# A change to a kernel

A Trainium2 kernel in raw Bass. Each change is traced through the code before it is run; then its result is given, and at the end why.

## The inputs

From the reference program:

~~~python
kernel_name = 'mk_vit_tower_cls_d2_tok_img1024_r4_52c7d8'
~~~

The reference program's inputs, by name, type and shape:

~~~text
x: float32 [16, 3, 96, 96]
cls_tok: float32 [1, 1, 256]
L0_tok_W_lin: float32 [256, 768]
L0_tok_b_lin: float32 [256]
L0_tok_class_token: float32 [1, 1, 256]
L0_tok_position_embeddings: float32 [1, 37, 256]
L0_attn_Wq: float32 [256, 1024]
L0_attn_Wk: float32 [256, 1024]
L0_attn_Wv: float32 [256, 1024]
L0_attn_Wg: float32 [256, 1024]
L0_attn_Wa: float32 [256, 16]
L0_attn_ba: float32 [16]
L0_attn_Wo: float32 [1024, 256]
L0_attn_gn_w: float32 [1024]
L0_attn_gn_b: float32 [1024]
L0_ffn_w_q: float32 [256, 512]
L0_ffn_w_k: float32 [256, 512]
L0_ffn_w_gate: float32 [256, 64]
L0_ffn_value_experts: float32 [8, 8, 256, 64]
L0_ffn_output_experts: float32 [8, 8, 64, 256]
L1_attn_key: float32 [512, 2, 256]
L1_attn_value: float32 [512, 2, 256]
L1_attn_mag_q: float32 []
L1_attn_dir_q: float32 [256, 256]
L1_attn_A_q: float32 [8, 256]
L1_attn_B_q: float32 [256, 8]
L1_attn_bias_q: float32 [256]
L1_attn_mag_v: float32 []
L1_attn_dir_v: float32 [256, 256]
L1_attn_A_v: float32 [8, 256]
L1_attn_B_v: float32 [256, 8]
L1_attn_bias_v: float32 [256]
L1_attn_k_w: float32 [256, 256]
L1_attn_k_b: float32 [256]
L1_attn_out_w: float32 [256, 256]
L1_attn_out_b: float32 [256]
L1_ffn_choice_w: float32 [8, 256]
L1_ffn_w1: float32 [8, 256, 512]
L1_ffn_w2: float32 [8, 512, 256]
~~~

## The kernel

This version passes the check below. Parts that the changes do not touch are left out, as marked.

~~~python
from contextlib import ExitStack
import numpy as np
import concourse.bass as bass
from concourse import mybir
F32 = mybir.dt.float32
F32R = mybir.dt.float32r
BF16 = mybir.dt.bfloat16
I32 = mybir.dt.int32
ALU = mybir.AluOpType
ACT = mybir.ActivationFunctionType
AXX = mybir.AxisListType.X
B, S, D = 16, 38, 256
T = B * S
HB, HT = B // 2, T // 2
# ... lines 15 to 17 left out
GMAX = 114
# ... lines 19 to 24 left out
E3, F3, CAP = 8, 512, S * 2 // 8
RC = 64
# ... lines 27 to 41 left out
CST = dict(ident=(0, 128), gn_block=(128, 128), ones=(256, 128), neg_upto=(384, 128), head_sel=(512, H0),
           pos_of=(530, S), image_of=(568, 6 * 8), iota=(664, CAP), desc=(673, E0))
NCST = 681
CSB = dict(ident=(0, 128), unseen_at=(128, 128), unseen=(256, 2 * GMAX + 76), causal=(560, 4 * GMAX),
           causal2=(1016, 4 * 76), same_pos=(1320, 512), other_image=(1832, 128), select=(1960, 4096))
PAD = 64 - S
NCSB = 6056
def psum_order():
    out = []
    add = lambda reader, *name: out.append((name, reader))
    halves = (0, 1)
    def norm(n):
        for hf in halves:
            add("dve", "mean", n, hf)
            add("dve", "meansq", n, hf)
    for hf in halves:
# ... lines 58 to 87 left out
    for hf in halves:
# ... lines 89 to 97 left out
        for hf in halves:
            add("act", "sel", j, hf)
    def value(j):
        for hf in halves:
# ... lines 102 to 105 left out
    for hf in halves:
# ... lines 107 to 155 left out
    for qd in range(4):
        add("dve", "pv2", qd)
    add("dve", "route")
    add("dve", "meansq3")
    add("act", "x_tok", 0)
    add("act", "x_tok", 1)
# ... lines 162 to 167 stand in the diff
        add("act", "scatter_t", hf)
    for e in range(E3 + 1):
        if e < E3:
            for f2 in range(2):
                add("act", "hid", e, f2)
        if e >= 1:
# ... lines 174 to 220 left out
def build(nc, io):
    with ExitStack() as ctx:
        def sem(name):
            return ctx.enter_context(nc.semaphore(name))
# ... lines 225 to 253 left out
        small_w = sb("small_w", [128, 128 + KC * WC + 4 * 512 + KC * RC])
        ident = cst[:, 0:128]
# ... lines 256 to 258 left out
        def constb(name):
            o, n = CSB[name]
            return csb[:, o:o + n]
# ... lines 262 to 276 left out
        cut = Cut(small_w)
# ... lines 278 to 281 left out
        choice3 = cut(KC * RC, "p (k n) -> p k n", k=KC)
        cut = Cut(region_x)
# ... lines 284 to 287 left out
        cut = Cut(region_x)
# ... lines 289 to 294 left out
        def by_group(piece):
            return (piece[:, 0:4 * GMAX], piece[:, 4 * GMAX:8 * GMAX], piece[:, 8 * GMAX:8 * GMAX + 4 * 76])
        head_sel = [a[:, 2 * T:2 * T + 8 * 128].rearrange("p (h j) -> p h j", h=8) for a in (act_hi, act_lo)]
        decay = by_group(cut(1216))
        att = by_group(cut(1216))
# ... lines 300 to 308 left out
        cut = Cut(region_x)
        q1, k1 = ([cut(T) for _ in range(2)] for _ in range(2))
        prob1 = [by_group(cut(1216)) for _ in range(2)]
        onehot_rows = region_x[0:64, cut.at:cut.at + T]
        ohwork = region_x[:, cut.at + T:cut.at + T + 384].rearrange("p (g n) -> p g n", g=6)
        prob1t = by_group(cut(1216))
# ... lines 315 to 325 left out
        cut = Cut(region_x)
# ... lines 327 to 334 left out
        cut = Cut(region_x)
        probs = cut(6 * E3, "p (g n) -> p g n", g=6)
        pwork = cut(6 * E3, "p (g n) -> p g n", g=6)
        psum3 = cut(6, "p (g n) -> p g n", g=6)
        pspread = cut(6 * 64, "p (g n) -> p g n", g=6)
        cut(6 * 64)
        pt = cut(2 * GMAX)
        x_space = cut(2 * S * S)
        ptt = cut(256)
        pick_space = region_x[:, cut.at:cut.at + 4 * 512]
        pick = cut(B * E3 * CAP)
        pickw = cut(B * E3 * CAP)
        y_tok = cut(B * D, "p (b n) -> p b n", b=B)
        x_tok = y_tok.rearrange("p b n -> p (b n)")[:, 0:6 * D].rearrange("p (g n) -> p g n", g=6)
        y_t = cut(KC * B * E3 * CAP, "p (k b e c) -> p k b e c", k=KC, b=B, e=E3)
        scatter_t = cut(T + PAD)
# ... lines 351 to 357 stand in the diff
        assert cut.at <= NX
        x_in = x_space[:, 0:KC * E3 * B * CAP].rearrange("p (k e b c) -> p k e b c", k=KC, e=E3, b=B)
        w_mlp = [cut(PIECE) for _ in range(3)] + [raw[:, i, :] for i in range(RAW)]
        assert cut.at <= NX
        onehot_hbm = nc.dram_tensor("onehot_rows", (64, T), F32, kind="Internal").ap()
        second = [(half[:, 0, 0:512], half[:, 0, 512:1024], half[:, 1, 0:512]) for half in (w_hi, w_lo)]
# ... lines 364 to 368 left out
        ring_all, ring = banks("ring", RING)
# ... lines 370 to 386 left out
        tiles_filled = sem("tiles_filled")
        act_evac = sem("act_evac")
        dve_evac = sem("dve_evac")
# ... lines 390 to 446 left out
        exp3_done = sem("exp3_done")
        shifted3 = sem("shifted3")
        spread_done = sem("spread_done")
        rank_done = sem("rank_done")
        pick_done = sem("pick_done")
        pickw_done = sem("pickw_done")
        stored = sem("stored")
        gout_hi_done = sem("gout_hi_done")
        ninth_set = sem("ninth_set")
        offset3_done = sem("offset3_done")
        warm_done = sem("warm_done")
        mean_done = sem("mean_done")
        res_filled = sem("res_filled")
        res_done = sem("res_done")
        def filled(*name):
            return FILL_NO[name] + 1
        def evacuated(*name):
            return READ_NO[name][1]
        def bank(*name):
            if name in IN_ACC:
                return four[IN_ACC[name]]
            return ring[TILE_NO[name] % RING]
# ... lines 469 to 488 left out
        def _(sp):
# ... lines 490 to 500 left out
            def load_mask(j):
# ... lines 502 to 504 left out
                for par in range(2):
                    row = (2 * c + par) * E0 + e
                    sp.dma_start(chosen[j % MASKS][64 * par:64 * par + 64, :],
                                 onehot_hbm[row:row + 1, :].to_broadcast([64, T])).then_inc(chosen_loaded[j % MASKS], 16)
# ... lines 509 to 533 left out
            for m in range(2 * E3):
# ... lines 535 to 547 left out
        def _(pe):
            mm = nc.tensor.matmul
            next_tile = [0]
            def open_tile(*name):
                assert PSUM_TILES[next_tile[0]][0] == name, (PSUM_TILES[next_tile[0]], name)
                next_tile[0] += 1
                if name in IN_ACC:
                    return four[IN_ACC[name]]
                n = TILE_NO[name]
                if n >= RING:
                    before_it, reader = RING_TILES[n - RING]
                    if reader == "act":
                        pe.wait_ge(act_evac, evacuated(*before_it))
                    else:
                        pe.wait_ge(dve_evac, evacuated(*before_it))
                return ring[n % RING]
            def keep_busy(count, tile=None, numbers=None):
                left, right = numbers or (constb("ident"), constb("select")[:, 0:512])
# ... lines 566 to 568 left out
            def norm(n):
                if n == 0:
                    pe.wait_ge(mean_done, 1)
                for hf in range(2):
# ... lines 573 to 581 left out
                    p = open_tile("mean", n, hf)
# ... lines 583 to 590 left out
                    p = open_tile("meansq", n, hf)
# ... lines 592 to 600 left out
            def project(name, w, rhs, n_out=1):
                p = open_tile(*name)
# ... lines 603 to 659 left out
            def weighted0(l):
                pe.wait_ge(dve_evac, evacuated("v0", l // 4, 5))
                pe.wait_ge(dve_evac, evacuated("score0", l, 3))
                for hf in range(2):
                    p = open_tile("pv0", l, hf)
                    for gi, (t0, r) in enumerate(GRP):
                        for par in range(2):
                            if t0 // HT == hf:
# ... lines 668 to 671 left out
                                last = mm(p[64 * par:64 * par + 64, t0 - hf * HT:t0 - hf * HT + r],
                                          v0[l // 4][0:r, gi, hd:hd + 64], a[0:r, o:o + r],
                                          start=(l < C0 - 1 or gi in (0, 2)), stop=True,
                                          skip_group_check=True)
# ... lines 676 to 750 left out
            for hf in range(2):
                pe.wait_ge(gsq_done, l + hf + 1)
                mm(bank("pv0", l, hf)[:, 0:HT].rearrange("p (b s) -> p b s", s=S), const("gn_block"),
                   gsum[:, HB * hf:HB * hf + HB].unsqueeze(2).to_broadcast([128, HB, S]),
                   start=False, stop=True, skip_group_check=True).then_inc(centred, 1)
# ... lines 756 to 779 left out
            def score1(c, small):
# ... lines 781 to 788 left out
                for x, (t0, r) in enumerate(groups):
                    for par in range(2):
                        last = mm(p[par][0:r, x * r:(x + 1) * r], q1[c % 2][64 * par:64 * par + 64, t0:t0 + r],
                                  k1[c % 2][64 * par:64 * par + 64, t0:t0 + r], start=False, stop=True,
                                  skip_group_check=True)
# ... lines 794 to 869 left out
            for c in range(-1, C1):
                for e in range(E0):
# ... lines 872 to 894 left out
                    if c == 0 and e >= 4:
# ... lines 896 to 898 left out
                        p = open_tile("dora", w, kc)
                        mm(p[:, 0:D], lora[:, (2 * w) * D + kc * 128:(2 * w) * D + (kc + 1) * 128],
                           lora[:, (2 * w + 1) * D:(2 * w + 2) * D], start=True, stop=True).then_inc(tiles_filled, 1)
                    if c == 1 and e == 5:
                        pe.wait_ge(dora_sq, 4)
                        p = open_tile("fro")
                        pe.wait_ge(loaded["choice"], 16)
                        for kc in range(KC):
                            mm(p[:, 16:16 + E3], mean_set[:, :], choice3[:, kc, 0:E3], start=(kc == 0), stop=(kc == KC - 1))
# ... lines 908 to 923 left out
            def project2nd(mc, run):
                t0, n = RUN2[run]
                tiles = [(open_tile("q2", mc, run)[:, 0:n], wq2_hl), (open_tile("k2", mc, run)[:, 0:n], wk2_hl)]
# ... lines 927 to 937 left out
            def scores2(mc, j0):
                pe.wait_ge(act_evac, evacuated("k2", mc, 1))
                pe.wait_ge(dve_evac, evacuated("q2", mc, 1))
                p = [open_tile("score2", mc, j) for j in (j0, j0 + 1)]
                for i in range(2):
                    mm(p[i][:, 0:320], constb("ident"), constb("same_pos")[:, 0:320], start=True, stop=True)
                for quad in range(QUADS):
                    qd, sg = quad % 4, quad // 4
                    for i in range(2):
                        rows2 = slice(32 * (j0 + i), 32 * (j0 + i) + 32)
                        last = mm(p[i][32 * qd:32 * qd + 32, 64 * sg:64 * sg + 64],
                                  q2[rows2, mc, 32 * quad:32 * quad + 32],
                                  kpair[rows2, mc, quad].rearrange("p e t -> p (e t)"),
                                  start=False, stop=True, skip_group_check=True)
# ... lines 952 to 961 left out
            def values2(g):
                pe.wait_ge(dve_evac, evacuated("score2", 0, 1 if g < 2 else 3))
                p = open_tile("v2", g)
# ... lines 965 to 984 left out
            p = [open_tile("pv2", qd) for qd in range(4)]
            for _ in range(FILL2):
                mm(p[0][:, 320:512], constb("ident"), constb("select")[:, 0:192], start=True, stop=True)
# ... lines 988 to 1004 left out
            def residual(k):
                for p in range(2):
                    for kc in range(KC):
                        for t in range(2):
                            b = 4 * k + 2 * p + t
                            at = kc * T + b * S
# ... lines 1011 to 1016 stand in the diff
                for gi in BY_HALF[3 * hf:3 * hf + 3]:
                    t0, n = GRP[gi]
                    for kc in range(KC):
                        last = mm(route[0:n, gi * RC:(gi + 1) * RC], h[:, kc, t0:t0 + n], choice3[:, kc, :],
                                  start=(kc == 0), stop=(kc == KC - 1))
            last.then_inc(tiles_filled, 1)
            for hf in range(2):
                pe.wait_ge(squared, 6 + hf + 1)
                for gi in BY_HALF[3 * hf:3 * hf + 3]:
                    t0, n = GRP[gi]
                    for kc in range(KC):
                        last = mm(meansq[0:n, gi * RC:(gi + 1) * RC], sq[:, hf, kc, t0 - hf * HT:t0 - hf * HT + n],
                                  mean_set[:, 0:RC], start=(kc == 0), stop=(kc == KC - 1))
            last.then_inc(tiles_filled, 1)
            def tokens_of(g2):
                p = open_tile("x_tok", g2)
                for i in range(2):
                    t0, r = GRP[2 * g2 + i]
                    for kc in range(KC):
                        last = nc.tensor.transpose(p[0:r, i * D + kc * 128:i * D + (kc + 1) * 128],
                                                   h[:, kc, t0:t0 + r], ident)
# ... lines 1038 to 1041 left out
            p = open_tile("probs_t")
            pe.wait_ge(spread_done, 1)
            for gi, (_, r) in enumerate(GRP):
                for x in range(BLOCKS[gi]):
                    at = 32 * (FIRST_BLOCK[gi] + x)
                    last = mm(p[at:at + 32, 0:S], pspread[0:r, gi, 32 * x:32 * x + 32], const("pos_of")[0:r, :],
                              start=(gi in (0, 2) or x == 1), stop=(gi > 3 or gi in (1, 3) and x == 0))
            last.then_inc(tiles_filled, 1)
# ... lines 1050 to 1068 stand in the diff
                for kc in range(KC):
                    last = mm(p[:, kc * n:(kc + 1) * n], x_tok[0:r, g, kc * 128:(kc + 1) * 128],
                              pick[0:r, at:at + n], start=True, stop=True)
                last.then_inc(tiles_filled, 1)
            residual(3)
            pe.wait_ge(pickw_done, 1)
            for hf in range(2):
                p = open_tile("scatter_t", hf)
# ... lines 1077 to 1085 left out
            for e in range(E3 + 1):
                if e < E3:
                    m = 2 * e
                    pe.wait_ge(mlp_loaded[m % 6], 16 * (m // 6 + 1))
                    for f2 in range(2):
                        p = open_tile("hid", e, f2)
# ... lines 1092 to 1097 left out
                if e >= 1:
# ... lines 1099 to 1101 left out
                    p = open_tile("y", e - 1)
# ... lines 1103 to 1108 left out
            pe.wait_ge(dve_evac, evacuated("y", E3 - 1))
            def tokens(b2):
                p = open_tile("y_tok", b2)
                for i in range(2):
                    for kc in range(KC):
                        b = 2 * b2 + i
                        last = nc.tensor.transpose(p[0:72, i * D + kc * 128:i * D + (kc + 1) * 128],
                                                   y_t[:, kc, b, :, :].rearrange("p e c -> p (e c)"), ident)
                last.then_inc(tiles_filled, 1)
            def scattered(b2):
                pe.wait_ge(act_evac, evacuated("y_tok", b2))
                k, p = b2 // 2, b2 % 2
                for t in range(2):
                    b = 2 * b2 + t
                    last = mm(four[k][64 * t:64 * t + 64, D * p:D * p + D], scatter_t[0:72, b * S:b * S + 64],
                              y_tok[0:72, b, :], start=False, stop=True, skip_group_check=True)
# ... lines 1125 to 1134 left out
        def _(act):
# ... lines 1136 to 1146 left out
            def norm(n):
                if n != 1:
                    nc.scalar.preload_act_table_set("natural_log_exp_and_others")
                def squares(hf):
# ... lines 1151 to 1159 left out
                    if n:
                        act.wait_ge(tiles_filled, filled("meansq", n - 1, hf))
# ... lines 1162 to 1169 left out
                def root(hf, step):
# ... lines 1171 to 1173 left out
                    A(rstd[:, hf], log_var[:, hf], ACT.Exp, scale=-0.5).then_inc(rstd_done, 1)
# ... lines 1175 to 1200 left out
            for x in range(2):
                A(head_sel[x][0:64], const("head_sel")[0:64, 8 * x:8 * x + 8].unsqueeze(2).to_broadcast([64, 8, 128]),
                  ACT.Copy)
            act.wait_ge(loaded["csb"], 16)
            for x in range(2):
                A(head_sel[x][64:128], constb("unseen_at")[64:128, :].unsqueeze(1).to_broadcast([64, 8, 128]),
                  ACT.Copy)
                last = A(cum_t[64:128, x * HT:(x + 1) * HT], constb("unseen")[64:128, :], ACT.Copy)
# ... lines 1209 to 1283 left out
            def rstd_of(l):
# ... lines 1285 to 1288 left out
                A(gstd[l % 2], gstd[l % 2], ACT.Exp, scale=-0.5).then_inc(last_rstd_done, 1)
# ... lines 1290 to 1314 left out
            def exponential(c, i):
                pr = part1(prob1[c % 2], i)
                act.wait_ge(dve_evac, evacuated("score1", c, i))
                A(pr, pr, ACT.Exp, scale=64 ** -0.5).then_inc(exp1_done, 1)
# ... lines 1319 to 1406 left out
            def exponentials2(i):
                act.wait_ge(dve_evac, evacuated("score2", i // 4, i % 4 + 1))
                two = prob2_all[:, 320 * i:320 * i + 640]
                A(two, two, ACT.Exp, scale=HD2 ** -0.5).then_inc(exp2_done, 2)
# ... lines 1411 to 1433 left out
            for hf in range(2):
                act.wait_ge(out2_added, 2 * hf + 2)
                act.wait_ge(tiles_filled, filled("meansq", 2, hf))
                A(sq[:, hf], h[:, :, hf * HT:(hf + 1) * HT], ACT.Square).then_inc(squared, 1)
            act.wait_ge(var_done, 7)
            A(rstd3[0:GMAX], var3[0:GMAX], ACT.Ln).then_inc(act_step, 1)
            stepped[0] += 1
# ... lines 1441 to 1449 stand in the diff
                act.wait_ge(tiles_filled, filled("x_tok", g // 2))
                last = A(x_tok[0:r, g, :], bank("x_tok", g // 2)[0:r, D * (g % 2):D * (g % 2) + D], ACT.Identity,
                         bias=offset3[0:r, g:g + 1], scale=rstd3[0:r, g:g + 1])
                if g % 2:
                    last.then_inc(act_evac, 1)
# ... lines 1455 to 1459 left out
            for e in range(E3):
# ... lines 1461 to 1472 left out
        def _(dve):
            V = nc.vector
            stepped = [0]
            def settle(ins):
                ins.then_inc(dve_step, 1)
                stepped[0] += 1
                dve.wait_ge(dve_step, stepped[0])
            def norm(n, position_major=False):
# ... lines 1481 to 1485 left out
                for hf in range(2):
# ... lines 1487 to 1489 left out
                    V.tensor_tensor(hc[:, hf], h[:, :, hf * HT:(hf + 1) * HT],
                                    bank("mean", n, hf)[:, 0:HT].unsqueeze(1).to_broadcast([128, KC, HT]),
                                    ALU.subtract).then_inc(dve_evac, 1)
                    dve.wait_ge(tiles_filled, filled("meansq", n, hf))
                    v = log_var[:, hf]
                    V.tensor_tensor(v, bank("meansq", n, hf)[:, 0:HT], v, ALU.subtract).then_inc(dve_evac, 1)
                    dve.wait_ge(dve_evac, evacuated("meansq", n, hf))
                    V.tensor_scalar(v, v, 0.0, EPS, ALU.max, ALU.add).then_inc(var_done, 1)
                for hf in range(2):
                    dve.wait_ge(rstd_done, 2 * n + hf + 1)
                    dve.wait_ge(dve_evac, evacuated("mean", n, hf))
                    if position_major:
                        for kc in range(KC):
                            o = hn[:, kc, :].rearrange("p (s b) -> p b s", b=B)[:, hf * HB:(hf + 1) * HB, :]
                            last = V.tensor_tensor(o, images(hc[:, hf, kc]), images(rstd[:, hf]), ALU.mult)
                    else:
                        last = V.tensor_tensor(hn[:, :, hf * HT:(hf + 1) * HT], hc[:, hf],
                                               rstd[:, hf].unsqueeze(1).to_broadcast([128, KC, HT]), ALU.mult)
# ... lines 1508 to 1512 left out
            V.tensor_copy(tokadd[:, :, 0:1], cols("cls").unsqueeze(2))
            V.tensor_tensor(tokadd[:, :, 1:2], tokadd[:, :, 1:2], cols("class_tok").unsqueeze(2), ALU.add)
            for kc in range(KC):
                last = V.tensor_scalar(tokadd[:, kc, 2:S], tokadd[:, kc, 2:S], col("b_lin", kc), None, ALU.add)
            settle(last)
            for kc in range(KC):
                last = V.tensor_copy(h[:, kc, :].rearrange("p (b s) -> p b s", s=S)[:, :, 0:2],
                                     tokadd[:, kc, 0:2].unsqueeze(1).to_broadcast([128, B, 2]))
            last.then_inc(tok_added, 1)
            V.tensor_scalar(kb_even_odd[:, 0, :], cols("k_b"), col("even"), None, ALU.mult)
            V.tensor_scalar(kb_even_odd[:, 1, :], cols("k_b"), col("odd"), None, ALU.mult)
            V.tensor_scalar(half_b[:, :], cols("gn_b"), 0.5, None, ALU.mult)
            V.tensor_scalar(half_w[:, 0], cols("gn_w"), 0.5, None, ALU.mult)
            V.tensor_scalar(half_w[:, 1], cols("gn_w"), -0.5, None, ALU.mult)
            dve.wait_ge(tok_added, 1)
            for hf in range(2):
                for mc in range(KC):
# ... lines 1530 to 1532 left out
                    V.tensor_tensor(o, p[:, 0:HB * NP].rearrange("p (b s) -> p b s", s=NP),
                                    tokadd[:, mc, 2:S].unsqueeze(1).to_broadcast([128, HB, NP]),
# ... lines 1535 to 1537 left out
            def split_norm(n):
                for hf in range(2):
                    half = slice(hf * HT, (hf + 1) * HT)
                    dve.wait_ge(hn_hi_done, 2 * n + hf + 1)
                    V.tensor_tensor(hn_lo[:, :, half], hn[:, :, half], hn_hi[:, :, half].bitcast(F32),
                                    ALU.subtract).then_inc(hn_lo_done, 1)
# ... lines 1544 to 1547 left out
            both = ((GMAX, 0, 4), (76, 4, 6))
            for r, a, b in both:
                last = V.tensor_tensor(la[0:r, a:b, :],
                                       p[0:r, a * WC:b * WC].rearrange("p (g n) -> p g n", n=WC)[:, :, 0:16],
                                       rows[0:r, 0:16].unsqueeze(1).to_broadcast([r, b - a, 16]), ALU.add)
            last.then_inc(dve_evac, 1)
            dve.wait_ge(dve_evac, evacuated("la"))
            for r, a, b in both:
                last = V.scalar_tensor_tensor(la_abs[0:r, a:b, :], la[0:r, a:b, :], -1.0, la[0:r, a:b, :],
                                              ALU.mult, ALU.max)
# ... lines 1558 to 1566 left out
            for r, a, b in both:
# ... lines 1568 to 1572 left out
            def group_moments(l):
# ... lines 1574 to 1577 left out
                settle(V.tensor_tensor(v, mean, mean, ALU.mult))
                settle(V.tensor_tensor(v, gstat[l % 2][:, 16:32], v, ALU.subtract))
                V.tensor_scalar(v, v, 0.0, EPS, ALU.max, ALU.add).then_inc(gvar_done, 1)
            def group_factors(l):
# ... lines 1582 to 1585 left out
                settle(V.tensor_scalar(gscale[l % 2], gstd[l % 2], half_w[:, 0, l:l + 1], None, ALU.mult))
                if l == C0 - 1:
                    return
                settle(V.scalar_tensor_tensor(gshift[l % 2], gstat[l % 2][:, 0:16], -1.0, gscale[l % 2], ALU.mult, ALU.mult))
                settle(V.tensor_scalar(gshift[l % 2], gshift[l % 2], half_b[:, l:l + 1], None, ALU.add))
            for c in range(C0):
                if c == 0:
                    for hf in range(2):
                        dve.wait_ge(cum_hi_done, hf + 1)
                        low = cum_t[32:48, hf * HT:(hf + 1) * HT]
                        V.tensor_tensor(low, bank("cum_t", hf)[32:48, 0:HT], low.bitcast(F32),
                                        ALU.subtract).then_inc(dve_evac, 1)
# ... lines 1598 to 1602 left out
                if c < C0:
                    if c == 4:
                        v_tiles(1)
                    for i in range(4):
# ... lines 1607 to 1609 left out
                        V.scalar_tensor_tensor(dst[:, hf * HT:(hf + 1) * HT], tanh_qk[i], 1.0,
                                               bank(name, c, hf)[:, 0:HT], ALU.add, ALU.mult).then_inc(dve_evac, 1)
                if c >= 2:
# ... lines 1613 to 1615 left out
                    V.tensor_tensor(o, o, gscale[l % 2].unsqueeze(2).to_broadcast([128, B, S]),
                                    ALU.mult).then_inc(gn_scaled, 1)
# ... lines 1618 to 1626 left out
                if c < C0:
                    for i in range(4):
# ... lines 1629 to 1634 left out
                        V.scalar_tensor_tensor(part1(att, i), bank("score0", c, i)[0:r, 0:n], 0.25,
                                               part1(decay, i), ALU.mult, ALU.mult).then_inc(dve_evac, 1)
                if c >= 2:
# ... lines 1638 to 1641 left out
                    V.scalar_tensor_tensor(osb[l % 2], tanh_g[l % 3], 1.0, osb[l % 2], ALU.add,
                                           ALU.mult).then_inc(gn_gated, 1)
                if c >= 1:
                    group_moments(c - 1)
                if 2 <= c < C0 - 1:
# ... lines 1647 to 1650 left out
                    V.tensor_tensor(act_lo[:, o:o + T], osb[l % 2], act_hi[:, o:o + T].bitcast(F32),
                                    ALU.subtract).then_inc(og_lo_done, 1)
# ... lines 1653 to 1665 left out
            V.tensor_tensor(o, o, gscale[(l - 1) % 2].unsqueeze(2).to_broadcast([128, B, S]),
                            ALU.mult).then_inc(gn_scaled, 1)
            group_moments(l)
            dve.wait_ge(gn_shifted, l)
            V.scalar_tensor_tensor(gated(l - 1), tanh_g[(l - 1) % 3], 1.0, gated(l - 1), ALU.add,
                                   ALU.mult).then_inc(gn_gated, 1)
            group_factors(l)
            dve.wait_ge(gate_raised, 1)
            for hf in range(2):
                half = slice(hf * HT, (hf + 1) * HT)
                dve.wait_ge(centred, hf + 1)
                V.tensor_tensor(images(gated(l)[:, half]), images(bank("pv0", l, hf)[:, 0:HT]),
                                gscale[l % 2][:, HB * hf:HB * hf + HB].unsqueeze(2).to_broadcast([128, HB, S]),
                                ALU.mult).then_inc(dve_evac, 1)
                dve.wait_ge(dve_evac, evacuated("pv0", l, hf))
                V.scalar_tensor_tensor(gated(l)[:, half], gated(l)[:, half], half_b[:, l:l + 1], tanh_g[l % 3][:, half],
                                       ALU.add, ALU.mult).then_inc(gn_gated, 1)
            for hf in range(2):
                dve.wait_ge(og_hi_done, l + 1 + hf)
                half, out = slice(hf * HT, (hf + 1) * HT), slice(2 * T + hf * HT, 2 * T + (hf + 1) * HT)
                V.tensor_tensor(act_lo[:, out], gated(l)[:, half], act_hi[:, out].bitcast(F32),
                                ALU.subtract).then_inc(og_last_done, 1)
# ... lines 1688 to 1711 left out
            def score1(c, i):
# ... lines 1713 to 1719 left out
                V.tensor_tensor(part1(prob1[c % 2], i).rearrange("p (x j) -> p x j", x=n), p3,
                                nm.unsqueeze(2).to_broadcast([r, n, r]), ALU.add).then_inc(dve_evac, 1)
            def weights1(c, i):
# ... lines 1723 to 1729 left out
                V.tensor_tensor(sm, sm, gmax[0:r, g0_:g1_, 2 * c + i % 2], ALU.mult).then_inc(scale1_done, 1)
# ... lines 1731 to 1747 left out
            def values_transposed(c):
                for i, (r, a, b) in enumerate(both):
# ... lines 1750 to 1752 left out
                    V.tensor_tensor(vals[0:r, a:b, :].rearrange("p g (h k) -> p g h k", h=2),
                                    bank("vt1", c, i)[0:r, 0:128 * (b - a)].rearrange("p (g h k) -> p g h k", h=2, k=64),
                                    gmax[0:r, a:b, 2 * c:2 * c + 2].unsqueeze(3).to_broadcast([r, b - a, 2, 64]),
                                    ALU.mult).then_inc(dve_evac, 1)
            def low_half(c):
                for hf in range(2):
# ... lines 1759 to 1762 left out
                    V.tensor_tensor(gout_lo[:, half], bank("pv1", c, hf)[:, 0:HT], gout_hi[:, half],
                                    ALU.subtract).then_inc(dve_evac, 1)
            def mask(c, e):
# ... lines 1766 to 1771 left out
                V.tensor_tensor(act_hl[:, :, o:o + T], gout_hl, chosen[i % MASKS].unsqueeze(1).to_broadcast([128, 2, T]),
                                ALU.mult).then_inc(masked, 1)
            def low_part(n):
# ... lines 1775 to 1778 left out
                V.tensor_tensor(w_lo[:, n % SPLIT, 0:width], raw[:, n % RAW, 0:width],
                                w_hi[:, n % SPLIT, 0:width].bitcast(F32), ALU.subtract).then_inc(lo_done, 1)
# ... lines 1781 to 1786 left out
            for c in range(-1, C1):
                for e in range(E0):
# ... lines 1789 to 1803 left out
                    if c == 1 and e == 5:
                        V.memset(choice3[:, :, E3:E3 + 1], 1.0 / D)
                        dve.wait_ge(tiles_filled, filled("fro"))
                        V.tensor_tensor(choice3[:, :, 0:E3], choice3[:, :, 0:E3],
                                        bank("fro")[:, 16:16 + E3].unsqueeze(1).to_broadcast([128, KC, E3]), ALU.subtract)
# ... lines 1809 to 1825 left out
            V.memset(var3, 1.0)
            V.memset(ninth, -2.0).then_inc(ninth_set, 1)
            for i, (w, high, low) in enumerate(zip((dora_w[0], wk2, dora_w[1]), (wq2_hl[0], wk2_hl[0], wv2_hl[0]),
                                                   (wq2_hl[1], wk2_hl[1], wv2_hl[1]))):
                dve.wait_ge(second_hi_done, i + 1)
                V.tensor_tensor(low, w, high.bitcast(F32), ALU.subtract).then_inc(second_lo_done, 1)
# ... lines 1832 to 1838 left out
            for run, (t0, n) in enumerate(RUN2):
                dve.wait_ge(hn_hi_done, 4 + run + 1)
                V.tensor_tensor(hn_lo[:, :, t0:t0 + n], hn[:, :, t0:t0 + n], hn_hi[:, :, t0:t0 + n].bitcast(F32),
                                ALU.subtract).then_inc(hn_lo_done, 1)
            dve.wait_ge(dora_done, 1)
            def queries2(mc, run):
                t0, n = RUN2[run]
                dve.wait_ge(tiles_filled, filled("q2", mc, run))
                V.tensor_scalar(q2[:, mc, t0:t0 + n], bank("q2", mc, run)[:, 0:n], fro[:, 8:9],
                                col("bias_q", mc), ALU.mult, ALU.add).then_inc(dve_evac, 1)
            def shift2(i):
# ... lines 1850 to 1855 left out
                settle(V.tensor_reduce(nm.rearrange("p (i x) -> p i x", i=2), p4, AXX, ALU.max, negate=True))
                V.tensor_tensor(prob2_all[:, 320 * i:320 * i + 640].rearrange("p (i x j) -> p i x j", i=2, j=32), p4,
                                nm.rearrange("p (i x) -> p i x", i=2).unsqueeze(3).to_broadcast([128, 2, 10, 32]),
                                ALU.add).then_inc(dve_evac, 2)
            def sums2(i):
                dve.wait_ge(exp2_done, i + 2)
                rd = rden2[:, 10 * i:10 * i + 20]
                settle(V.tensor_reduce(rd, prob2_all[:, 320 * i:320 * i + 640].rearrange("p (x j) -> p x j", j=32),
                                       AXX, ALU.add))
                V.reciprocal(rd, rd).then_inc(rden2_done, 2)
# ... lines 1866 to 1886 left out
            for mc in range(KC):
                for qd in range(4):
# ... lines 1889 to 1892 left out
                    last = V.scalar_tensor_tensor(o, p[:, :, 1, :], col("odd"), o, ALU.mult, ALU.add)
                    last.then_inc(*((dve_evac, 1) if mc else (o2_odd_done, 1)))
            for hf in range(2):
                for mc in range(KC):
                    dve.wait_ge(out2_filled, 2 * hf + mc + 1)
                    p = four[2 * hf + mc]
                    hh = h[:, mc, hf * HT:(hf + 1) * HT].rearrange("p (b s) -> p s b", s=S)
# ... lines 1900 to 1981 stand in the diff
                n = r // S * E3 * CAP
                b0, b1 = t0 // S, (t0 + r) // S
                for kc in range(KC):
                    last = V.tensor_copy(x_in[:, kc, :, b0:b1, :].rearrange("p e b c -> p b e c"),
                                         bank("gather", g)[:, kc * n:(kc + 1) * n]
                                         .rearrange("p (b e c) -> p b e c", b=b1 - b0, e=E3))
                last.then_inc(dve_evac, 1)
            for e in range(E3):
# ... lines 1990 to 1997 left out
        def _(pool):
# ... lines 1999 to 2008 left out
            def settle(ins):
                ins.then_inc(pool_step, 1)
                stepped[0] += 1
                pool.wait_ge(pool_step, stepped[0])
            def split(n):
                width = PIECES[n][1]
                pool.wait_ge(hi_done, n + 1)
                G.tensor_tensor(w_lo[:, n % SPLIT, 0:width], raw[:, n % RAW, 0:width],
                                w_hi[:, n % SPLIT, 0:width].bitcast(F32), ALU.subtract).then_inc(lo_done, 1)
# ... lines 2018 to 2024 left out
            for c in range(C0):
                if c >= 2:
# ... lines 2027 to 2029 left out
                    G.tensor_tensor(o, o, gshift[l % 2].unsqueeze(2).to_broadcast([128, B, S]),
# ... lines 2031 to 2041 left out
            G.tensor_tensor(o, o, gshift[l % 2].unsqueeze(2).to_broadcast([128, B, S]), ALU.add).then_inc(gn_shifted, 1)
            for l in (C0 - 3, C0 - 2):
                pool.wait_ge(og_hi_done, l + 1)
                mine = slice(T * (l % 2), T * (l % 2) + T)
                G.tensor_tensor(act_lo[:, mine], osb[l % 2], act_hi[:, mine].bitcast(F32),
                                ALU.subtract).then_inc(og_lo_done, 1)
# ... lines 2048 to 2054 left out
            settle(G.tensor_tensor(fro[:, 6:8], fro[:, 4:6], exponents[:, 0:2], ALU.pow))
            settle(G.tensor_scalar(fro[:, 6:8], fro[:, 6:8], 1e-8, None, ALU.add))
            settle(G.tensor_tensor(fro[:, 6:8], fro[:, 6:8], exponents[:, 2:4], ALU.pow))
            mags = vec[:, VEC["mag_q"][0]:VEC["mag_q"][0] + 2]
            G.tensor_tensor(fro[:, 8:10], fro[:, 6:8], mags, ALU.mult).then_inc(dora_done, 1)
            sum_squares(2)
            for i in range(8):
                pool.wait_ge(rden2_done, i + 1)
# ... lines 2063 to 2070 stand in the diff
                            ALU.mult).then_inc(pickw_done, 1)
def constants():
    f = np.zeros((128, NCST), np.float32)
    b = np.zeros((128, NCSB), np.float32)
    def put(a, table, name, v):
        o, n = table[name]
        a[:v.shape[0], o:o + n] = v.reshape(v.shape[0], -1)
    i = np.arange(128)
    put(f, CST, "ident", np.eye(128))
# ... lines 2080 to 2086 left out
    put(f, CST, "image_of", np.stack([t[:, None] // S + b0 - 4 * q == np.arange(8)[None] for b0, q in zip(first, FIRST_BLOCK)], 1))
    put(f, CST, "iota", np.tile(np.arange(1, CAP + 1), (128, 1)))
    put(f, CST, "desc", np.tile(E0 - np.arange(E0), (128, 1)))
    put(b, CSB, "ident", np.eye(128))
# ... lines 2091 to 2109 left out
    put(b, CSB, "other_image", np.repeat(1024.0 * other, E3, 1))
# ... lines 2111 to 2114 left out
    put(b, CSB, "select", sel.reshape(64, -1))
# ... lines 2116 to 2133 left out
def lay_out(i):
# ... lines 2135 to 2159 left out
    out = {
# ... lines 2161 to 2166 left out
        "mlp": np.concatenate([w for e in range(E3) for w in (
# ... lines 2168 to 2171 left out
        "choice": feat(np.pad(g["L1_ffn_choice_w"].T, ((0, 0), (0, RC - E3)))),
# ... lines 2173 to 2185 left out
~~~

## The check

Each version is built for the chip and then run in the instruction-level simulator with its race detector on. The run must end, and the outputs must be finite and agree with the reference within bounds. A version can fail by a data race, a semaphore race, a deadlock, NaN or inf, wrong values, a read of memory that it has not written, or a refusal by the build. The simulator fills memory that was never written with NaN and refuses most reads of bytes that still belong to an earlier tile.

## Change 1, to the kernel above

~~~diff
--- before.py
+++ after.py
@@ -162,6 +162,7 @@
     add("dve", "probs_t")
     add("act", "x_tok", 2)
     add("dve", "rank_t")
+    add("dve", "value_t")
     for g in BY_HALF:
         add("dve", "gather", g)
     for hf in halves:
@@ -351,7 +352,8 @@
         hid = [cut(4 * B * CAP) for _ in range(2)]
         cut(2 * HT * KC)
         res = pick_space.rearrange("p (k n) -> p k n", k=4)
-        top8, next8, ninth = (cut(8) for _ in range(3))
+        top8, ninth = (cut(8) for _ in range(2))
+        cut(8)
         rest8, rest9, taken, slot = (cut(S) for _ in range(4))
         mean3, var3, rstd3, offset3 = (cut(6) for _ in range(4))
         cut(S * S - 24 - 4 * S - 24)
@@ -1011,6 +1013,8 @@
                             mm(four[k][64 * t:64 * t + 64, D * p + 128 * kc:D * p + 128 * kc + 128],
                                h_all[:, at:at + 64], ident, start=(p == 0 and kc == 0), stop=True, skip_group_check=True)
             route, meansq = open_tile("route"), open_tile("meansq3")
+            for p in (route, meansq):
+                mm(p[:, 4 * RC:6 * RC], constb("ident"), constb("select")[:, 0:2 * RC], start=True, stop=True)
             pe.wait_ge(dve_evac, evacuated("fro"))
             for hf in range(2):
                 pe.wait_ge(out2_added, 2 * hf + 2)
@@ -1050,19 +1054,23 @@
             tokens_of(2)
             p = open_tile("rank_t")
             residual(1)
-            pe.wait_ge(dve_evac, evacuated("probs_t"))
-            mm(p[0:GMAX, 0:128], pt[:, 0:GMAX], ident, start=True, stop=True)
             mm(p[0:GMAX, 128:256], constb("ident")[0:GMAX, 0:GMAX], constb("other_image")[0:GMAX, :],
-               start=False, stop=True, skip_group_check=True)
+               start=True, stop=True, skip_group_check=True)
             pe.wait_ge(rank_done, 1)
             mm(p[0:GMAX, 128:256], pt[:, GMAX:2 * GMAX], ident, start=False, stop=True,
                skip_group_check=True).then_inc(tiles_filled, 1)
+            p = open_tile("value_t")
+            pe.wait_ge(dve_evac, evacuated("probs_t"))
+            mm(p[0:GMAX, 0:128], pt[:, 0:GMAX], ident, start=True, stop=True).then_inc(tiles_filled, 1)
             residual(2)
             first = open_tile("gather", 0)
             pe.wait_ge(act_evac, evacuated("x_tok", 2))
             for g in BY_HALF:
                 t0, r = GRP[g]
-                pe.wait_ge(pick_done, t0 // HT + 1)
+                if t0 < HT:
+                    pe.wait_ge(pick_done, 1)
+                else:
+                    pe.wait_ge(dve_evac, evacuated("rank_t"))
                 p = open_tile("gather", g) if g else first
                 n = r // S * E3 * CAP
                 at = t0 // S * E3 * CAP
@@ -1441,9 +1449,7 @@
             act.wait_ge(act_step, stepped[0])
             A(rstd3[0:GMAX], rstd3[0:GMAX], ACT.Exp, scale=-0.5).then_inc(rstd_done, 1)
             act.wait_ge(shifted3, 1)
-            for r, a, b in ((GMAX, 0, 4), (76, 4, 6)):
-                last = A(pwork[0:r, a:b, :], pwork[0:r, a:b, :], ACT.Exp)
-            last.then_inc(exp3_done, 1)
+            A(pwork[0:GMAX], pwork[0:GMAX], ACT.Exp).then_inc(exp3_done, 1)
             act.wait_ge(offset3_done, 1)
             for g in range(6):
                 r = GRP[g][1]
@@ -1900,82 +1906,66 @@
                     V.scalar_tensor_tensor(hh, p[:, 0:HT].rearrange("p (s b) -> p s b", b=HB), col("out_b", mc), hh,
                                            ALU.add, ALU.add).then_inc(out2_added, 1)
             dve.wait_ge(tiles_filled, filled("route"))
-            by_group = lambda p, a, b: p[:, a * RC:b * RC].rearrange("p (g n) -> p g n", n=RC)
+            by_group = lambda p: p[0:GMAX, 0:6 * RC].rearrange("p (g n) -> p g n", n=RC)
             p = bank("route")
-            for r, a, b in both:
-                last = V.tensor_reduce(psum3[0:r, a:b, 0], by_group(p[0:r], a, b)[:, :, 0:E3], AXX, ALU.max)
+            last = V.tensor_reduce(psum3[0:GMAX, :, 0], by_group(p)[:, :, 0:E3], AXX, ALU.max)
             settle(last)
-            for r, a, b in both:
-                V.tensor_tensor(pwork[0:r, a:b, :], by_group(p[0:r], a, b)[:, :, 0:E3],
-                                psum3[0:r, a:b, :].to_broadcast([r, b - a, E3]), ALU.subtract)
-            for r, a, b in both:
-                last = V.tensor_copy(mean3[0:r, a:b], by_group(p[0:r], a, b)[:, :, E3])
+            V.tensor_tensor(pwork[0:GMAX, :, :], by_group(p)[:, :, 0:E3],
+                            psum3[0:GMAX, :, :].to_broadcast([GMAX, 6, E3]), ALU.subtract)
+            last = V.tensor_copy(mean3[0:GMAX], by_group(p)[:, :, E3])
             last.then_inc(dve_evac, 1)
             dve.wait_ge(dve_evac, evacuated("route"))
             dve.wait_ge(ninth_set, 1)
-            for r, a, b in both:
-                last = V.tensor_tensor(offset3[0:r, a:b], mean3[0:r, a:b], mean3[0:r, a:b], ALU.mult)
+            last = V.tensor_tensor(offset3[0:GMAX], mean3[0:GMAX], mean3[0:GMAX], ALU.mult)
             settle(last)
             dve.wait_ge(tiles_filled, filled("meansq3"))
-            for r, a, b in both:
-                last = V.tensor_tensor(var3[0:r, a:b], by_group(bank("meansq3")[0:r], a, b)[:, :, 0],
-                                       offset3[0:r, a:b], ALU.subtract)
+            last = V.tensor_tensor(var3[0:GMAX], by_group(bank("meansq3"))[:, :, 0],
+                                   offset3[0:GMAX], ALU.subtract)
             last.then_inc(dve_evac, 1)
             dve.wait_ge(dve_evac, evacuated("meansq3"))
             V.tensor_scalar(var3[0:GMAX], var3[0:GMAX], 0.0, EPS, ALU.max, ALU.add).then_inc(var_done, 1)
             dve.wait_ge(rstd_done, 7)
-            for r, a, b in both:
-                last = V.tensor_tensor(pwork[0:r, a:b, :], pwork[0:r, a:b, :],
-                                       rstd3[0:r, a:b].unsqueeze(2).to_broadcast([r, b - a, E3]), ALU.mult)
+            last = V.tensor_tensor(pwork[0:GMAX, :, :], pwork[0:GMAX, :, :],
+                                   rstd3[0:GMAX].unsqueeze(2).to_broadcast([GMAX, 6, E3]), ALU.mult)
             last.then_inc(shifted3, 1)
-            for r, a, b in both:
-                last = V.scalar_tensor_tensor(offset3[0:r, a:b], mean3[0:r, a:b], -1.0, rstd3[0:r, a:b],
-                                              ALU.mult, ALU.mult)
+            last = V.scalar_tensor_tensor(offset3[0:GMAX], mean3[0:GMAX], -1.0, rstd3[0:GMAX],
+                                          ALU.mult, ALU.mult)
             last.then_inc(offset3_done, 1)
             dve.wait_ge(exp3_done, 1)
-            for r, a, b in both:
-                last = V.tensor_reduce(psum3[0:r, a:b, 0], pwork[0:r, a:b, :], AXX, ALU.add)
+            last = V.tensor_reduce(psum3[0:GMAX, :, 0], pwork[0:GMAX, :, :], AXX, ALU.add)
             settle(last)
-            for r, a, b in both:
-                last = V.reciprocal(psum3[0:r, a:b, :], psum3[0:r, a:b, :])
+            last = V.reciprocal(psum3[0:GMAX, :, :], psum3[0:GMAX, :, :])
             settle(last)
-            for r, a, b in both:
-                last = V.tensor_tensor(probs[0:r, a:b, :], pwork[0:r, a:b, :],
-                                       psum3[0:r, a:b, :].to_broadcast([r, b - a, E3]), ALU.mult)
+            last = V.tensor_tensor(probs[0:GMAX, :, :], pwork[0:GMAX, :, :],
+                                   psum3[0:GMAX, :, :].to_broadcast([GMAX, 6, E3]), ALU.mult)
             settle(last)
             image_of = const("image_of").rearrange("p (g b) -> p g b", g=6)
-            for r, a, b in both:
-                n, images_of = b - a, 8 if a == 0 else 4
-                last = V.tensor_tensor(pspread[0:r, a:b, 0:images_of * E3].rearrange("p g (b e) -> p g b e", e=E3),
-                                       probs[0:r, a:b, :].unsqueeze(2).to_broadcast([r, n, images_of, E3]),
-                                       image_of[0:r, a:b, 0:images_of].unsqueeze(3).to_broadcast([r, n, images_of, E3]),
-                                       ALU.mult)
-            last.then_inc(spread_done, 1)
+            V.tensor_tensor(pspread[0:GMAX].rearrange("p g (b e) -> p g b e", e=E3),
+                            probs[0:GMAX].unsqueeze(2).to_broadcast([GMAX, 6, 8, E3]),
+                            image_of[0:GMAX].unsqueeze(3).to_broadcast([GMAX, 6, 8, E3]),
+                            ALU.mult).then_inc(spread_done, 1)
             dve.wait_ge(tiles_filled, filled("probs_t"))
-            p = bank("probs_t")
-            V.tensor_copy(pt[:, 0:GMAX].rearrange("p (i s) -> p i s", i=3),
-                          p[:, 0:S].unsqueeze(1).to_broadcast([128, 3, S])).then_inc(dve_evac, 1)
-            dve.wait_ge(dve_evac, evacuated("probs_t"))
-            p_be = pt[:, 0:S]
+            p_be = bank("probs_t")[:, 0:S]
             settle(V.max(out=top8, in_=p_be))
             settle(V.match_replace(out=rest8, in_to_replace=top8, in_values=p_be, imm_value=-1.0))
-            settle(V.max(out=next8, in_=rest8))
-            dve.wait_ge(ninth_set, 1)
-            settle(V.tensor_copy(ninth[:, 0:1], next8[:, 0:1]))
+            settle(V.tensor_reduce(ninth[:, 0:1], rest8, AXX, ALU.max))
             settle(V.match_replace(out=rest9, in_to_replace=ninth, in_values=rest8, imm_value=-1.0))
             settle(V.tensor_scalar(taken, rest9, 0.0, None, ALU.is_lt))
             settle(V.tensor_tensor_scan(slot, const("ones")[:, 0:S], taken, 0.0, ALU.mult, ALU.add))
             V.tensor_tensor(pt[:, GMAX:2 * GMAX].rearrange("p (i s) -> p i s", i=3),
                             slot.unsqueeze(1).to_broadcast([128, 3, S]), taken.unsqueeze(1).to_broadcast([128, 3, S]),
                             ALU.mult).then_inc(rank_done, 1)
+            V.tensor_copy(pt[:, 0:GMAX].rearrange("p (i s) -> p i s", i=3),
+                          p_be.unsqueeze(1).to_broadcast([128, 3, S])).then_inc(dve_evac, 1)
             dve.wait_ge(tiles_filled, filled("rank_t"))
             for hf in range(2):
                 mine = slice(64 * hf, 64 * hf + 64)
                 last = V.tensor_tensor(pick[0:GMAX, :].rearrange("p (a c) -> p a c", c=CAP)[:, mine, :],
                                        bank("rank_t")[0:GMAX, 128:256][:, mine].unsqueeze(2).to_broadcast([GMAX, 64, CAP]),
                                        const("iota")[0:GMAX, :].unsqueeze(1).to_broadcast([GMAX, 64, CAP]), ALU.is_equal)
-                last.then_inc(pick_done, 1)
-            V.tensor_copy(ptt[0:GMAX, 0:128], bank("rank_t")[0:GMAX, 0:128]).then_inc(dve_evac, 1)
+                last.then_inc(*((dve_evac, 1) if hf else (pick_done, 1)))
+            dve.wait_ge(tiles_filled, filled("value_t"))
+            V.tensor_copy(ptt[0:GMAX, 0:128], bank("value_t")[0:GMAX, 0:128]).then_inc(dve_evac, 1)
             for g in BY_HALF:
                 t0, r = GRP[g]
                 dve.wait_ge(tiles_filled, filled("gather", g))
@@ -2063,8 +2053,7 @@
                 p3 = prob2[i].rearrange("p (x j) -> p x j", j=32)
                 G.tensor_tensor(p3, p3, rden2[:, 10 * i:10 * i + 10].unsqueeze(2).to_broadcast([128, 10, 32]),
                                 ALU.mult).then_inc(prob2_scaled, 1)
-            pool.wait_ge(pick_done, 2)
-            pool.wait_ge(dve_evac, evacuated("rank_t"))
+            pool.wait_ge(dve_evac, evacuated("value_t"))
             G.tensor_tensor(pickw[0:GMAX, :].rearrange("p (a c) -> p a c", c=CAP),
                             pick[0:GMAX, :].rearrange("p (a c) -> p a c", c=CAP),
                             ptt[0:GMAX, 0:128].unsqueeze(2).to_broadcast([GMAX, 128, CAP]),
~~~

### Trace

1. The diff, hunk by hunk.
 - `psum_order`: a ring tile `value_t` (reader dve) after `rank_t`.
 - Layout: `next8` goes; `ninth` moves 8 columns down; an unnamed `cut(8)` keeps the total.
 - PE, route: filler matmuls into columns 256:384 of `route` and `meansq3`.
 - PE, ranking: `rank_t` keeps only columns 128:256, and the value transpose goes to `value_t`. Second-half gathers wait on `dve_evac` instead of `pick_done`.
 - ACT: one `Exp` over `pwork[0:GMAX]`.
 - DVE: six groups per instruction on 114 rows; top-9 read from PSUM; `ninth` by a reduce; the `pt` copy after the ranks; the second pick half increments `dve_evac`; `ptt` comes from `value_t`.
 - Pool: one wait, `evacuated("value_t")`.

2. Rows 76..113 of groups 4 and 5. Who writes them before DVE reads `by_group(p)`? The loop matmuls write `route[0:n, ...]` with n = 76 there. The filler writes `p[:, 4 * RC:6 * RC]`, columns 256..383 on all 128 rows, before them in PE order. A later `start=(kc == 0)` on 76 rows reaches quadrants 0..95; does it wipe rows 76..95? The Trainium skill's PSUM page says that such a start clears bits and not data, so the filler's numbers stay. The first such matmul overwrites rows 0..75. DVE waits for `filled("route")` or `filled("meansq3")`, incremented by the last matmul after the filler. Closed.

3. Filler operands: `constb("ident")` and `constb("select")[:, 0:2 * RC]` are the types and pair that `keep_busy` uses, and the `FILL2` loop uses them just before. N = 128, output 512 bytes inside a 2 KiB bank. Both tiles have been opened, so the ring waits precede the writes. Legal.

4. Values in those rows. `sel.reshape(64, -1)` fills 64 rows of a zeroed table, so rows 76..113 carry 0. Max 0, `pwork` 0, mean 0, variance 0, then `max 0, add EPS`, so Ln and Exp are finite. `exp(0)` is 1, the sum 8, `probs` 1/8. `probs_t` multiplies only `pspread[0:r]`, r = 76, so these rows never leave. `rstd3[0:GMAX]` is fully written by ACT. `image_of` is 6*8 wide in a zeroed table. Finite, and harmless.

5. `pspread` now fills all 64 columns for groups 4 and 5; the buffer is `cut(6 * 64)`, exactly 384 columns. PE reads 32-column blocks only. The broadcast views keep partition plus three free dimensions, as before. Closed.

6. Dependent DVE pairs: reduce to subtract goes through `settle`; `pwork` and `mean3` share a queue and the wait is on the later increment `dve_evac`; `offset3`, `var3` and `probs` each keep their settle or wait. The merged ACT `Exp` follows `shifted3`, and DVE's sum follows `exp3_done`. Closed.

7. `ninth`. Columns up to `hid` and the 1216 gap: 4242 to `pick_space`, + 1152 + 1152 + 4096 + 2304 + 634 + 1152 + 1216 = 15948. `top8` is 15948..15955, the new `ninth` 15956..15963 (formerly `next8`). The early `V.memset(ninth, -2.0)` now touches 15956 instead of 15964. Could an older tenant end between? The layout of lines 327 to 334 is left out; the printed pieces give no boundary there. `top8` does not overlap. The removed `ninth_set` wait has an earlier copy after `evacuated("route")`, still on DVE. The reduce writes column 0 with the maximum of `rest8`, equal to the first value of the old `next8`; the other seven stay -2.0 and match neither -1.0 nor a probability.

8. Top-9 from PSUM: `V.max` and `match_replace` take `bank("probs_t")[:, 0:S]`, with `top8` in SBUF. One PSUM tensor input each; the skill's PSUM page excepts the MATCH_VALUE_LOAD pairs even from the two-input limit. The same 128 x 38 values were copied whole before, so they are written. The bank may not be reused before the `pt` copy increments `dve_evac`, and that copy follows the settled reads. Closed.

9. Tile order. PE opens `probs_t`, x_tok 2, `rank_t`, `value_t`, gather 0: the list's order. DVE evacuates `probs_t` (after `rank_done`), `rank_t`, `value_t`, gathers: the same count order. `tiles_filled` gets `rank_t`, then `value_t`. No number is swapped.

10. Deadlock? PE waits `rank_done`, which DVE reaches from `probs_t` alone; then PE fills `rank_t`. PE next opens `value_t` and waits for the `probs_t` evacuation, issued right after `rank_done`. RING is not printed; `four` holds four of eight banks, so at most four can be in the ring. With 4, `value_t` waits on x_tok 1 (act), gather 0 on `probs_t`, the next on x_tok 2, the third on `rank_t`, the fourth on `value_t`. DVE evacuates `rank_t` and `value_t` before any gather, needing only fills already issued. With 3 or 2 the predecessors are likewise earlier evacuations. No cycle.

11. Rank accumulation. `other_image` now has `start=True` on 128:256, rows 0..113; the `pt` matmul adds with `start=False` on the same rows and columns. Formerly the value transpose cleared the bits and `other_image` overwrote. Same sum. `value_t` has its own start and increment.

12. Value path: the copy of `pt[:, 0:GMAX]` carries the `dve_evac` that PE awaits before the transpose. DVE reads `rank_t` while PE writes `value_t`: distinct ring tiles, so distinct banks. `ptt` follows `filled("value_t")`.

13. Pick waits. The first half (64 of 128 a-columns, images 0..7) increments `pick_done`; the second increments `dve_evac` as `rank_t`'s evacuation. Gathers with t0 < 304 need images 0..7; the others wait for `evacuated("rank_t")`. Is the first half ordered for Pool, which now waits only on `dve_evac`? The skill states VectorE's queue is strict FIFO, and the `value_t` copy comes after both halves, whose last reader of `rank_t` is the second half. Pool reads `pick` and `ptt` after it. `pick_done` reaches 1 only; printed waits ask 1. Other waits would be in left-out lines.

14. Weighing. No fault follows from the printed lines. The riskiest new access is the 114-row read of `route` columns 256..383, closed by the filler matmul with `start=True` over all 128 rows. The residual doubt is the moved early memset of `ninth` over an unseen tenant. The forecast is a pass.

Verdict before the run: it passes the check (chance of passing: 85 in 100).

### Result

The version passed the check.

## Why change 1 passed

A near version failed with a data race:

~~~text
PsumBankConflict: PSUM bank conflict (core 0): DVE READ(ring) and the earlier PE WRITE(ring) both use PSUM bank 2, partitions 0-31, and nothing orders them: the earlier instruction is PE instruction #2373 and engine DVE is only synchronized with PE instructions through #2372.
Prior Instruction I-3218 :  PE Matmult wait:S[dve_evac]>=226 out=[dt.float32@ring_set+1024:[[2048, 114], [1, 128]]] in=[dt.float32@cst_set:[[681, 128], [1, 128]], dt.float32@region_x_set+870:[[20500, 128], [1, 114]]] start_tensor_calc=True stop_tensor_calc=True tile_size=(128, 128) tile_position=(0, 0)  update:S[tiles_filled]++1
[cut]
~~~

From that version to this one (the hunks that bear on the fault; 3 others are left out):

~~~diff
--- before.py
+++ after.py
@@ -163,4 +163,5 @@
     add("act", "x_tok", 2)
     add("dve", "rank_t")
+    add("dve", "value_t")
     for g in BY_HALF:
         add("dve", "gather", g)
@@ -1059,8 +1059,8 @@
             pe.wait_ge(rank_done, 1)
             mm(p[0:GMAX, 128:256], pt[:, GMAX:2 * GMAX], ident, start=False, stop=True,
-               skip_group_check=True).then_inc(rank_turned, 1)
+               skip_group_check=True).then_inc(tiles_filled, 1)
+            p = open_tile("value_t")
             pe.wait_ge(dve_evac, evacuated("probs_t"))
-            mm(p[0:GMAX, 0:128], pt[:, 0:GMAX], ident, start=True, stop=True,
-               skip_group_check=True).then_inc(tiles_filled, 1)
+            mm(p[0:GMAX, 0:128], pt[:, 0:GMAX], ident, start=True, stop=True).then_inc(tiles_filled, 1)
             residual(2)
             first = open_tile("gather", 0)
@@ -1955,5 +1958,5 @@
             V.tensor_copy(pt[:, 0:GMAX].rearrange("p (i s) -> p i s", i=3),
                           p_be.unsqueeze(1).to_broadcast([128, 3, S])).then_inc(dve_evac, 1)
-            dve.wait_ge(rank_turned, 1)
+            dve.wait_ge(tiles_filled, filled("rank_t"))
             for hf in range(2):
                 mine = slice(64 * hf, 64 * hf + 64)
@@ -1961,7 +1964,7 @@
                                        bank("rank_t")[0:GMAX, 128:256][:, mine].unsqueeze(2).to_broadcast([GMAX, 64, CAP]),
                                        const("iota")[0:GMAX, :].unsqueeze(1).to_broadcast([GMAX, 64, CAP]), ALU.is_equal)
-                last.then_inc(pick_done, 1)
-            dve.wait_ge(tiles_filled, filled("rank_t"))
-            V.tensor_copy(ptt[0:GMAX, 0:128], bank("rank_t")[0:GMAX, 0:128]).then_inc(dve_evac, 1)
+                last.then_inc(*((dve_evac, 1) if hf else (pick_done, 1)))
+            dve.wait_ge(tiles_filled, filled("value_t"))
+            V.tensor_copy(ptt[0:GMAX, 0:128], bank("value_t")[0:GMAX, 0:128]).then_inc(dve_evac, 1)
             for g in BY_HALF:
                 t0, r = GRP[g]
~~~

The easiest place to break was the ranking. PE writes the value transpose while DVE reads the ranks, and nothing orders the two. `p = open_tile("value_t")` keeps this right: the transpose lands in the next ring tile, another bank, and the `ptt` copy waits for `filled("value_t")`.

In the near version the same `mm(p[0:GMAX, 0:128], pt[:, 0:GMAX], ident, ...)` wrote `rank_t`'s bank. DVE passed `dve.wait_ge(rank_turned, 1)`, which covers PE only through #2372, and read columns 128:256. The message names PE #2373, writing `ring_set+1024` with 114 rows of 128 and reading `region_x_set+870`. `pt` starts at 48 + 48 + 6 + 384 + 384 = 870, so this is the value transpose. The DVE instruction is cut from the message; it is likely the first `pick` half.

The rule comes from the message and the Trainium skill's PSUM page: two engines on one bank and quadrant must be ordered even at disjoint columns. The page says the chip raises an error there (not run).

The 114-row reads hold too: the filler writes columns 256:384 on all 128 rows first.

The trace in hindsight. The forecast was right. Step 12 decided it: "distinct ring tiles, so distinct banks"; the near run shows the shared bank failing. Step 14 ranked the `route` read as riskiest, while the near fault lay in step 12's pair. Step 10 rested on an unprinted RING, taken as at most four; the message's row pitch of 2048 elements is 2048 × 4 / 2048 = 4 banks, which agrees. Step 7's sum recounts to 15948; its doubt about an earlier tenant under the moved `ninth` rested on left-out lines, and the pass settles it for the simulator. Any `pick_done` waits in left-out lines, which step 13 left open, did no harm either.

To carry over. When a PSUM tile is filled in two parts and a reader is released after the first, check whether the second write falls in the same bank and quadrants; disjoint columns do not separate the engines, while a tile in another bank does.
